# A change to a kernel

A Trainium2 kernel in raw Bass. Each change is traced through the code before it is run; then its result is given, and at the end why.

## The inputs

From the reference program:

~~~python
kernel_name = 'mk_xattn_ffn_d1_seqx_r8_01d8c2'
~~~

The reference program's inputs, by name, type and shape:

~~~text
x: float32 [1, 1024, 128]
ctx_1024: float32 [1, 6404, 128]
L0_xattn_Wk: float32 [128, 128]
L0_xattn_Wv: float32 [128, 128]
L0_xattn_bv: float32 [128]
L0_xattn_Wq: float32 [128, 128]
L0_xattn_bq: float32 [128]
L0_xattn_Wo: float32 [128, 128]
L0_xattn_bo: float32 [128]
L0_ffn_wqkv: float32 [2, 128, 1536]
L0_ffn_q_scale: float32 [2, 64]
L0_ffn_k_scale: float32 [2, 64]
L0_ffn_wo: float32 [2, 512, 128]
L0_ffn_ln_g: float32 [2, 128]
L0_ffn_ln_b: float32 [2, 128]
L0_ffn_w1: float32 [2, 128, 682]
L0_ffn_b1: float32 [2, 682]
L0_ffn_w2: float32 [2, 341, 128]
L0_ffn_b2: float32 [2, 128]
~~~

## The kernel

This version passes the check below. Parts that the changes do not touch are left out, as marked.

~~~python
from contextlib import ExitStack
import numpy as np
import concourse.bass as bass
from concourse import mybir
ALU = mybir.AluOpType
ACT = mybir.ActivationFunctionType
AX_X = mybir.AxisListType.X
F32 = mybir.dt.float32
F32R = mybir.dt.float32r
P = 128
MASKED = -1e30
class Shapes:
# ... lines 13 to 19 left out
def shape_constants(n, heads_dim, window):
# ... lines 21 to 27 left out
    scale = base[None, :] ** power[:, None]
    scale = np.concatenate([scale, scale], axis=-1)
    cos, sin = np.cos(freqs), np.sin(freqs)
    sign = np.where(np.arange(heads_dim) < heads_dim // 2, -1.0, 1.0).astype(np.float32)
    rot = np.stack([np.stack([cos * scale, cos / scale], 1),
                    np.stack([sin * scale * sign, sin / scale * sign], 1)], 1)
# ... lines 34 to 38 left out
    ident = np.eye(P)
# ... lines 40 to 42 left out
    mats = np.stack([ident, down, edge], 1)
    return (np.ascontiguousarray(rot, np.float32), np.ascontiguousarray(mask, np.float32),
            np.ascontiguousarray(mats, np.float32))
def xattn_ffn_kernel(nc, x, ctx_1024, Wk, Wv, bv, Wq, bq, Wo, bo,
# ... lines 47 to 51 left out
    DEPTH = wqkv.shape[0]
    INNER = wqkv.shape[2] // 3
    HD = q_scale.shape[1]
    H = INNER // HD
    HID = sh.hid
    WIN = HD
    SCALE = float(1.0 / np.sqrt(np.float32(D)))
    QK_SCALE = 8.0
# ... lines 60 to 107 left out
    VS = 4
# ... lines 109 to 112 left out
    with ExitStack() as ctx:
        def sem(name):
            return ctx.enter_context(nc.semaphore(name))
        def sb(name, shape, dt=F32, stack=ctx):
            return stack.enter_context(nc.sbuf_tensor(name, shape, dt))
        psum = ctx.enter_context(nc.psum_tensor("psum", [P, 8, 512], F32))
# ... lines 119 to 121 left out
        ident, down, edge = mat[:, 0, :], mat[:, 1, :], mat[:, 2, :]
# ... lines 123 to 125 left out
        minus_half = sb("minus_half", [P, 2 * H])
# ... lines 127 to 161 left out
        ctx.enter_context(second)
        taken_bytes = [0]
        def f(name, shape, dt=F32):
            taken_bytes[0] += 4 * int(np.prod(shape[1:]))
            return sb(name, shape, dt, second)
        wqkv_sb = f("wqkv_sb", [P, DEPTH, 3 * INNER])
        rotl = f("rotl", [P, DEPTH, NT, 2, 2, HD])
        sc_b = f("sc_b", [P, 2, DEPTH, HD])
        mask = f("mask", [P, 2, WIN + P])
        mask_r = f("mask_r", [P, 2, WIN + P], F32R)
        ident_r = f("ident_r", [P, P], F32R)
        assert taken_bytes[0] <= 4 * 2 * NKEYS
        kTh = f("kTh", [P, H // 2, WIN + NT * P])
        hT0 = f("hT0", [P, WIN + NT * P + 4])
        qk = f("qk", [P, 2, H, HD])
        sq = f("sq", [P, 2 * H, HD])
# ... lines 178 to 186 stand in the diff
        hT = [hT0, f("hT1", [P, WIN + NT * P + 4])]
        wo_sb = f("wo_sb", [P, DEPTH, INNER // P, D])
        wbsb = f("wbsb", [P, DEPTH, 2 * HID])
        w2_sb = f("w2_sb", [P, DEPTH, NBLK, D])
        b1c = f("b1c", [P, DEPTH, 2, NBLK])
        lnc = f("lnc", [P, 2, DEPTH])
        v_prev = f("v_prev", [WIN, VS, INNER])
        mx = f("mx", [P, H])
        nb = f("nb", [P, 2, H])
        z = f("z", [P, 2, H])
        rz = f("rz", [P, H])
        prob = f("prob", [P, 2, H // 2, WIN + P])
        ptA = f("ptA", [P, 2, H // 2, P])
        ptB = f("ptB", [WIN, 2, H // 2, WIN])
        oT = f("oT", [P, INNER // P, P])
        y1 = [f(f"yatt{l}", [P, NT, D]) for l in range(DEPTH)]
# ... lines 203 to 213 left out
        ld_x, ld_w, ld_t, ld_m, ld_b = (sem(s) for s in ("ld_x", "ld_w", "ld_t", "ld_m", "ld_b"))
        LOADS = 5
        ld_c = [sem(f"ld_c{i}") for i in range(LOADS)]
        ld_s, ld_bq = sem("ld_s"), sem("ld_bq")
        stored = sem("stored")
        norm_parts = [slice(0, NT // 2), slice(NT // 2, NT), slice(0, NT - 2), slice(NT - 2, NT)]
        ld_qkv, ld_g, ld_k, ld_wo, ld_f = (sem(s) for s in ("ld_qkv", "ld_g", "ld_k", "ld_wo", "ld_f"))
        half_set = sem("half_set")
        dve_link, act_link, pool_link = sem("dve_link"), sem("act_link"), sem("pool_link")
        var_ready, rstd_ready, xn_ready = sem("var_ready"), sem("rstd_ready"), sem("xn_ready")
        pre_pe, pre_act = sem("pre_pe"), sem("pre_act")
        q_low, bvr_ready, bias_made = sem("q_low"), sem("bvr_ready"), sem("bias_made")
        x_turned, x_moved, q_made, q_high = sem("x_turned"), sem("x_moved"), sem("q_made"), sem("q_high")
        ct_ready, ct_high, ct_low = sem("ct_ready"), sem("ct_high"), sem("ct_low")
        vh_ready, vl_ready = sem("vh_ready"), sem("vl_ready")
        scores_ready, scores_moved = sem("scores_ready"), sem("scores_moved")
        max_ready, prob_ready = sem("max_ready"), sem("prob_ready")
        ring_ready, high_ready, ring_done = sem("ring_ready"), sem("high_ready"), sem("ring_done")
        pv_done, accb_ready, acc_read = sem("pv_done"), sem("accb_ready"), sem("acc_read")
        alpha_in, alpha_ready = sem("alpha_in"), sem("alpha_ready")
        last_made, last_read = sem("last_made"), sem("last_read")
        y0_ready = sem("y0_ready")
        x_out = sem("x_out")
        pads_set = sem("pads_set")
        rot_ready, ends_set, const_ready = sem("rot_ready"), sem("ends_set"), sem("const_ready")
# ... lines 239 to 246 stand in the diff
                             "a_wo", "a_y1"))
        m_left = sem("m_left")
        m_sh, m_h2, m_var, m_rs, m_hn, m_hT, m_h2T, m_w1, m_gelu, m_mid, m_w2, m_y = (
            sem(s) for s in ("m_sh", "m_h2", "m_var", "m_rs", "m_hn", "m_hT", "m_h2T", "m_w1", "m_gelu",
                             "m_mid", "m_w2", "m_y"))
        block = ctx.enter_context(nc.Block())
        x_tok = x.rearrange("a (t p) d -> p (a t) d", p=P)
        out_tok = out.rearrange("a (t p) d -> p (a t) d", p=P)
        ctx_whole = ctx_1024[0, 0:KT * P, :].rearrange("(p t) d -> p t d", p=P)
        piece = KT // LOADS
        FFN_LOADS = 2 + DEPTH * (3 * NBLK + 2)
        G_LOADS = 3 * DEPTH
        @block.sync
        def _(sp):
            sp.dma_start(x_sb[:, :, :], x_tok).then_inc(ld_x, 16)
            sp.dma_start(ident, mats[:, 0, :]).then_inc(ld_m, 16)
# ... lines 263 to 275 left out
            sp.dma_start(bob[:, :], bo.rearrange("(a d) -> a d", a=1).broadcast_to([P, D])).then_inc(ld_b, 16)
# ... lines 277 to 282 left out
            for l in range(DEPTH):
                sp.dma_start(rotl[:, l, :, :, :, :],
                             rot_tab.rearrange("p t (c k d) -> p t c k d", c=2, k=2)).then_inc(ld_g, 16)
                for i, s in enumerate((q_scale, k_scale)):
                    sp.dma_start(sc_b[:, i, l, :], s[l:l + 1, :].broadcast_to([P, HD])).then_inc(ld_g, 16)
# ... lines 288 to 302 left out
            for n in range(N_UNITS):
                sp.wait_ge(f_v_moved, n + 1)
                if n >= VS:
                    sp.wait_ge(a_o, 2 * (n - VS + 2))
                sp.dma_start(v_prev[:, n % VS, :], v_sb[WIN:2 * WIN, n % VS, :]).then_inc(f_vp[n % VS], 16)
# ... lines 308 to 315 left out
        def cross_tensor(pe):
            def turn_context(i):
                if i >= 4:
                    pe.wait_ge(ct_low, i - 3)
                for s_, t in enumerate(range(T_CT * i, min(T_CT * i + T_CT, KT + 1))):
                    b = psum[:, 4 + i % 4, s_ * P:(s_ + 1) * P]
                    if t < KT:
                        pe.wait_ge(ld_c[t // piece], 16)
                        m = pe.transpose(b, raw[:, t, :], ident)
                    else:
                        pe.wait_ge(ld_t, 16)
                        m = pe.transpose(b[:, 0:TAIL], rawt[0:TAIL, :], ident[0:TAIL, 0:TAIL])
                m.then_inc(ct_ready, 1)
            def turn_x(b):
                pe.wait_ge(xn_ready, b + 1)
                for t in range(4):
                    m = pe.transpose(psum[:, 2 + b, t * P:(t + 1) * P], y_sb[0][:, 4 * b + t, :], ident)
# ... lines 333 to 341 left out
            pe.transpose(psum[:, 0, 0:D], w4[:, 3, :], ident)
# ... lines 343 to 375 left out
            def turn(u, g):
# ... lines 377 to 381 left out
                for s, (c0, rows, _) in enumerate(group(h, g)):
                    for j in range(2):
                        m = pe.transpose(b[0:rows, s * 256 + j * P:s * 256 + (j + 1) * P],
                                         Sh[h][:, j, c0:c0 + rows], ident)
# ... lines 386 to 445 left out
        def is_unit(n):
            return 0 <= n < N_UNITS
# ... lines 448 to 452 left out
        for n in range(-2, LAST_STEP):
            own = [(kind, n + 2) for kind in ("yT", "q", "k", "v")] if is_unit(n + 2) else []
            following = [(kind, n + 1) for kind in ("qT", "kT")] if is_unit(n + 1) else []
# ... lines 456 to 464 left out
        taken = {"yT": f_hT, "q": f_q_moved, "k": f_k_moved, "v": f_v_moved, "qT": f_qT_moved, "kT": f_kT_moved,
                 "w2": m_y, "hn": m_h2T, "shift": m_h2}
        def front_bank(kind, n):
            return fat[kind, n] % 2
# ... lines 469 to 474 left out
        def turn_y(pe, n):
# ... lines 476 to 481 left out
            pe.transpose(b[:, 0:P], y_sb[l][:, t, :], ident).then_inc(f_yT, 1)
        def project(pe, n):
            l, t = place(n)
            if n == 0:
                pe.wait_ge(ld_qkv, 16)
            pe.wait_ge(f_hT, n + 1)
            h = hT[l][:, WIN + t * P:WIN + (t + 1) * P]
            for i, (kind, made) in enumerate((("q", f_q), ("k", f_k), ("v", f_v))):
                b = enter_front(pe, kind, n)
                pe.matmul(b[:, 0:INNER], h, wqkv_sb[:, l, i * INNER:(i + 1) * INNER], start=True, stop=True)\
                  .then_inc(made, 1)
        def turn_qk(pe, n):
            pe.wait_ge(f_rsum, n + 1)
            b = enter_front(pe, "qT", n)
            for a_ in range(H // 2):
                m = pe.transpose(b[:, a_ * P:(a_ + 1) * P],
                                 ra[:, n % 2, 0, 2 * a_:2 * a_ + 2, :].rearrange("p h d -> p (h d)"), ident)
            m.then_inc(f_qT, 1)
            pe.wait_ge(f_kn, n + 1)
# ... lines 501 to 507 stand in the diff
        def att_scores(pe, n, hg):
            l, t = place(n)
            pe.wait_ge(f_qT_moved, n + 1)
            pe.wait_ge(f_kT_moved, n + 1)
            if n == 0 and hg == 0:
                pe.wait_ge(const_ready, 2)
                pe.wait_ge(ends_set, 1)
            if n:
                pe.wait_ge(a_tA, 2 * (n - 1) + hg + 1)
                if moved_b(2 * (n - 1) + hg):
                    pe.wait_ge(a_tB, moved_b(2 * (n - 1) + hg))
            for b in range(2):
                pe.matmul(psum[:, 2 + 2 * hg + b, 0:2 * (WIN + P)].rearrange("p (h k) -> p h k", h=2), ident_r[:, :],
                          mask_r[:, min(t, 1), :].unsqueeze(1).broadcast_to([P, 2, WIN + P]), start=True, stop=False)
            for e in range(2):
                pr = 2 * hg + e
                for b in range(2):
                    rows = slice(b * HD, (b + 1) * HD)
# ... lines 526 to 528 left out
        def att_turn(pe, n, hg):
            l, t = place(n)
            pe.wait_ge(a_pn, 2 * n + hg + 1)
            for e in range(H // 2):
                m = pe.transpose(psum[:, 2 + 2 * hg, e * P:(e + 1) * P], prob[:, hg, e, WIN:WIN + P], ident)
            m.then_inc(a_t, 1)
            if t:
                for e in range(H // 2):
                    m = pe.transpose(psum[0:WIN, 3 + 2 * hg, e * WIN:(e + 1) * WIN], prob[0:WIN, hg, e, 0:WIN],
                                     ident[0:WIN, 0:WIN])
                m.then_inc(a_tb, 1)
        def att_weigh(pe, n, hg):
            l, t = place(n)
            i = 2 * n + hg
            pe.wait_ge(a_tA, i + 1)
            pe.wait_ge(f_v_moved, n + 1)
            if t:
                pe.wait_ge(a_tB, moved_b(i))
                pe.wait_ge(f_vp[(n - 1) % VS], 16 * ((n - 1) // VS + 1))
            if hg == 0 and n:
                pe.wait_ge(a_oTm, n)
            elif hg == 0:
                pe.wait_ge(accb_ready, UNITS)
            for pr in range(H // 4 * hg, H // 4 * (hg + 1)):
                heads = [(2 * pr + c, slice(c * HD, (c + 1) * HD)) for c in range(2)]
                for hd, rows in heads:
                    m = pe.matmul(psum[rows, 7, pr * P:(pr + 1) * P], v_sb[:, n % VS, hd * HD:(hd + 1) * HD],
                                  ptA[:, hg, hd % (H // 2), :], start=True, stop=not t, skip_group_check=True)
                if t:
                    for hd, rows in heads:
                        m = pe.matmul(psum[rows, 7, pr * P:pr * P + WIN], v_prev[:, (n - 1) % VS, hd * HD:(hd + 1) * HD],
                                      ptB[:, hg, hd % (H // 2), :], start=False, stop=True, skip_group_check=True)
            m.then_inc(a_o, 1)
        def out_proj(pe, n):
            l, t = place(n)
            if n == 0:
                pe.wait_ge(ld_wo, 16)
                pe.wait_ge(last_read, 1)
            else:
                pe.wait_ge(a_y1, n)
            pe.wait_ge(a_oTm, n + 1)
            for a_ in range(INNER // P):
                m = pe.matmul(psum[:, 6, 0:D], oT[:, a_, :], wo_sb[:, l, a_, :], start=(a_ == 0),
                              stop=(a_ == INNER // P - 1))
            m.then_inc(a_wo, 1)
        wborder = [(kind, b) for b in range(NBLK) for kind in (1, 0)]
        def shift(pe, k):
# ... lines 576 to 581 left out
            for s in range(GT):
                t = g * GT + s
                o = bank[:, s * HD:(s + 1) * HD]
                m = pe.matmul(o, down, y1[l][:, t, HD:D], start=True, stop=(t == 0), skip_group_check=True)
                if t:
                    m = pe.matmul(o, edge, y1[l][:, t - 1, HD:D], start=False, stop=True, skip_group_check=True)
            m.then_inc(m_sh, 1)
        def turn_hn(pe, k):
            pe.wait_ge(m_hn, k + 1)
            bank = enter_front(pe, "hn", k)
            for s in range(GT):
                m = pe.transpose(bank[:, s * P:(s + 1) * P], hn[:, s, :], ident)
# ... lines 594 to 606 left out
        def feed_out(pe, k):
            l = k // NG_F
            bank = enter_front(pe, "w2", k)
            pe.wait_ge(m_mid, (k + 1) * NBLK)
            for s in range(GT):
                for b, (c0, w) in enumerate(blk):
                    rows = w if b < NBLK - 1 else B2_ROW + 1
                    m = pe.matmul(bank[:, s * D:(s + 1) * D], mid[0:rows, b, s * P:(s + 1) * P], w2_sb[0:rows, l, b, :],
                                  start=(b == 0), stop=(b == NBLK - 1), skip_group_check=True)
            m.then_inc(m_w2, 1)
        @block.tensor
        def _(pe):
            cross_tensor(pe)
            for n in range(0, LAST_STEP):
                feed = group_from(n, 2) is not None
                if is_unit(n + 2) and not feed:
# ... lines 623 to 628 stand in the diff
                    feed_out(pe, group_from(n, 2))
                    if is_unit(n + 1):
                        turn_qk(pe, n + 1)
                if n == 0:
# ... lines 633 to 655 stand in the diff
        def _(act):
            def context_high(i):
                c0, w = 512 * i, min(512, NKEYS - 512 * i)
                act.wait_ge(ct_ready, i + 1)
                act.copy(keyT[:, 0, c0:c0 + w], psum[:, 4 + i % 4, 0:w]).then_inc(ct_high, 1)
            def move_x(b):
                act.wait_ge(x_turned, b + 1)
                act.copy(qT[:, b * 512:(b + 1) * 512], psum[:, 2 + b, :]).then_inc(x_moved, 1)
            def query_high(b):
                act.wait_ge(q_made, b + 1)
                act.activation(qh[:, 0, b * 512:(b + 1) * 512], psum[:, b, :], ACT.Identity, bias=bqk).then_inc(q_high, 1)
            def values_high(i):
                if i < LOADS:
                    act.wait_ge(ld_c[i], 16)
                    ts = slice(i * piece, (i + 1) * piece)
                    act.copy(vals[:, 0, ts, :], raw[:, ts, :]).then_inc(vh_ready, 1)
                else:
                    act.wait_ge(ld_t, 16)
                    act.copy(vals[0:TAIL, 0, KT, :], rawt[0:TAIL, :]).then_inc(vh_ready, 1)
            context_high(0)
            act.wait_ge(pre_pe, 1)
            act.copy(pre[:, :], psum[:, 0, 0:2 * D + 1]).then_inc(pre_act, 1)
            move_x(0)
            act.wait_ge(pre_pe, 2)
            act.copy(wvo[:, :], psum[:, 1, 0:D]).then_inc(pre_act, 1)
# ... lines 681 to 693 left out
            def high(u, g):
# ... lines 695 to 700 left out
                if all(r == P for _, r, _ in tiles):
                    w = len(tiles)
                    act.copy(turned[:, k % RING, 0:w, 0, :],
                             psum[:, 4 + at["T", u, g] % 2, 0:256 * w].rearrange("p (a b) -> p a b", b=256))\
                       .then_inc(high_ready, 1)
                else:
                    for s, (_, r, _) in enumerate(tiles):
                        m = act.copy(turned[0:r, k % RING, s, 0, :],
                                     psum[0:r, 4 + at["T", u, g] % 2, 256 * s:256 * (s + 1)])
                    m.then_inc(high_ready, 1)
            def expo(u, j, c):
# ... lines 712 to 714 left out
                s = Sh[h][:, j, c0:c0 + sum(widths)]
                act.activation(s, s, ACT.Exp, bias=nmax[:, u, j:j + 1],
                               accum_out=zpart[:, u, j, c:c + 1]).then_inc(prob_ready, 1)
            def acc_b(u):
                act.wait_ge(pv_done, (u + 1) * NG)
                if u:
                    act.wait_ge(acc_read, u)
                act.copy(accb[:, :], psum[:, 7, 0:256]).then_inc(accb_ready, 1)
            def alphas(p):
                act.wait_ge(alpha_in, p + 1)
                act.activation(al[:, :, :], al[:, :, :], ACT.Exp).then_inc(alpha_ready, 1)
            def key_move(n):
                act.wait_ge(f_k, n + 1)
                if n:
                    act.wait_ge(f_ra, n)
# ... lines 730 to 735 stand in the diff
                if n:
                    act.wait_ge(f_ss, n)
                act.activation(sq[:, :, :], qk[:, :, :, :].rearrange("p k h d -> p (k h) d"), ACT.Square).then_inc(f_sq, 1)
            def qk_turned(n):
                l, t = place(n)
                act.wait_ge(f_qT, n + 1)
                if n >= 2:
                    act.wait_ge(a_s, 2 * (n - 1))
                act.copy(qTh[:, n % 2, :, :], psum[:, front_bank("qT", n), :].rearrange("p (a t) -> p a t", t=P))\
                   .then_inc(f_qT_moved, 1)
                act.wait_ge(f_kT, n + 1)
                if n >= NT:
                    act.wait_ge(a_s, 2 * min(n - NT + 2, NT))
                c = WIN + t * P
                act.copy(kTh[:, :, c:c + P], psum[:, front_bank("kT", n), :].rearrange("p (a t) -> p a t", t=P))\
                   .then_inc(f_kT_moved, 1)
            def probs(n, hg):
                i = 2 * n + hg
                act.wait_ge(a_nb, i + 1)
                if i >= 2:
                    act.wait_ge(a_t, i - 1)
                    if moved_b(i - 2):
                        act.wait_ge(a_tb, moved_b(i - 2))
                if n >= 2 and hg == 0:
                    act.wait_ge(a_pn, 2 * (n - 1))
                for e in range(H // 2):
# ... lines 762 to 768 stand in the diff
                i = 2 * n + hg
                act.wait_ge(a_t, i + 1)
                if i >= 2:
                    act.wait_ge(a_o, i - 1)
                act.copy(ptA[:, hg, :, :], psum[:, 2 + 2 * hg, :].rearrange("p (a t) -> p a t", t=P)).then_inc(a_tA, 1)
            def o_turned(n):
                act.wait_ge(a_o, 2 * n + 2)
                if n:
                    act.wait_ge(a_wo, n)
                act.copy(oT[:, :, :], psum[:, 7, :].rearrange("p (a t) -> p a t", t=P)).then_inc(a_oTm, 1)
            def shifted(k):
                act.wait_ge(m_sh, k + 1)
                if k:
                    act.wait_ge(m_hn, k)
                act.copy(h2[:, :, HD:D], psum[:, front_bank("shift", k), 0:GT * HD].rearrange("p (s d) -> p s d", d=HD))\
                   .then_inc(m_h2, 1)
            def hn_turned(k):
# ... lines 786 to 789 left out
                act.activation(h2T[:, :], psum[:, front_bank("hn", k), :], ACT.Identity, bias=lnc[:, 1, l:l + 1],
                               scale=lnc[:, 0, l:l + 1]).then_inc(m_h2T, 1)
            def gates(k):
                l = k // NG_F
                act.activation(warm[:, :], minus_half[0:1, 0:1], ACT.Gelu)
                if k:
                    act.wait_ge(m_mid, k * NBLK)
                for b, (c0, w) in enumerate(blk):
                    act.wait_ge(m_w1, 2 * NBLK * k + 2 * b + 1)
                    act.activation(gl[0:w, b, :], psum[0:w, 6, :], ACT.Gelu,
                                   bias=b1c[0:w, l, 1, b:b + 1]).then_inc(m_gelu, 1)
            for j, c in exp_steps.values():
                expo(0, j, c)
            for u in range(UNITS):
                for g in range(NG):
                    high(u, g)
                    if g in exp_late:
                        expo(u, *exp_late[g])
                    if g in exp_steps and u + 1 < UNITS:
                        expo(u + 1, *exp_steps[g])
                    if g == 4 and merges_at(u) is not None:
                        alphas(merges_at(u))
# ... lines 812 to 821 stand in the diff
                            qk_turned(0)
                acc_b(u)
            for n in range(0, LAST_STEP):
                feed = group_from(n, 2) is not None
                if is_unit(n - 1):
                    o_turned(n - 1)
                if feed:
                    gates(group_from(n, 2))
                if is_unit(n):
# ... lines 831 to 836 stand in the diff
                    probs(n, 1)
# ... lines 838 to 847 stand in the diff
                    squares(n + 2)
                if group_from(n, 0) is not None:
                    shifted(group_from(n, 0))
        @block.gpsimd
        def _(pool):
            pool.memset(minus_half[:, :], -0.5).then_inc(half_set, 1)
            pool.wait_ge(half_set, 1)
            def powers(i, tiles):
                pool.wait_ge(var_ready, i + 1)
                pool.tensor_tensor(rstd[:, tiles, 0], rstd[:, tiles, 0], minus_half[:, tiles], ALU.pow).then_inc(rstd_ready, 1)
            powers(0, norm_parts[0])
            powers(1, norm_parts[1])
            for i in range(LOADS):
                ts = slice(i * piece, (i + 1) * piece)
                pool.wait_ge(vh_ready, i + 1)
                pool.tensor_tensor(vals[:, 1, ts, :], raw[:, ts, :], vals[:, 0, ts, :].bitcast(F32), ALU.subtract)\
                    .then_inc(vl_ready, 1)
            pool.wait_ge(vh_ready, LOADS + 1)
            pool.tensor_tensor(vals[0:TAIL, 1, KT, :], rawt[0:TAIL, :], vals[0:TAIL, 0, KT, :].bitcast(F32),
                               ALU.subtract).then_inc(vl_ready, 1)
            powers(2, norm_parts[2])
            pool.wait_ge(ld_k, 16)
# ... lines 870 to 875 stand in the diff
                    r = rotl[:, l, :, 0, k, :]
                    m = pool.tensor_tensor(r, r, sc_b[:, k, l, :].unsqueeze(1).broadcast_to([P, NT, HD]), ALU.mult)
                    for e in range(2):
                        r = rotl[:, l, :, 1, k, e * hh:(e + 1) * hh]
                        m = pool.tensor_tensor(r, r, sc_b[:, k, l, (1 - e) * hh:(2 - e) * hh].unsqueeze(1)
                                               .broadcast_to([P, NT, hh]), ALU.mult)
                m.then_inc(rot_ready, 1)
            def rotate(n):
                l, t = place(n)
                if t == 0:
                    pool.wait_ge(rot_ready, l + 1)
                pool.wait_ge(f_q_moved, n + 1)
                pool.wait_ge(f_k_moved, n + 1)
                if n:
                    pool.wait_ge(f_rsum, n)
                for e in range(2):
                    m = pool.tensor_tensor(rb[:, :, :, e * hh:(e + 1) * hh], qk[:, :, :, (1 - e) * hh:(2 - e) * hh],
                                           rotl[:, l, t, 1, :, e * hh:(e + 1) * hh].unsqueeze(2).broadcast_to([P, 2, H, hh]),
                                           ALU.mult)
                m.then_inc(f_rb, 1)
                pool.wait_ge(f_rb, n + 1)
# ... lines 897 to 905 stand in the diff
                if k:
                    pool.wait_ge(m_hn, k)
                pool.tensor_copy(h2[:, :, 0:HD], y1[l][:, g * GT:(g + 1) * GT, 0:HD]).then_inc(m_left, 1)
                pool.wait_ge(m_var, k + 1)
                pool.tensor_tensor(frs[:, :], fve[:, :], minus_half[:, 0:GT], ALU.pow).then_inc(m_rs, 1)
            for n in range(-2, LAST_STEP):
                if is_unit(n + 2):
                    rotate(n + 2)
                if n == 1:
                    powers(3, norm_parts[3])
                if group_from(n, 0) is not None:
                    left_half(group_from(n, 0))
        @block.vector
        def _(dve):
            links = [0]
# ... lines 921 to 937 left out
            def normalise(i, ts=None):
                dve.wait_ge(rstd_ready, i + 1)
                for t in range(NT)[norm_parts[i]] if ts is None else ts:
                    m = dve.tensor_scalar(y_sb[0][:, t, :], x_sb[:, t, :], mv[:, t, 0:1], rstd[:, t, 0:1],
                                          ALU.subtract, ALU.mult)
# ... lines 943 to 957 left out
            dve.tensor_copy(bvr[:, :], bvc[:, 0:1].broadcast_to([P, P])).then_inc(bvr_ready, 1)
# ... lines 959 to 970 left out
            def move_scores(u, j, c):
# ... lines 972 to 980 left out
                if wa == wb:
                    dve.tensor_scalar(S[:, j, c0:c0 + 2 * wa].rearrange("p (a b) -> p a b", a=2),
                                      psum[:, 2 * (k % 2):2 * (k % 2) + 2, 0:wa], SCALE, None, ALU.mult, ALU.max,
                                      accum_out=cmax[:, u, j, c:c + 1]).then_inc(scores_moved, 1)
                    dve.wait_ge(scores_moved, k + 1)
                else:
                    link(dve.tensor_scalar(S[:, j, c0:c0 + wa], psum[:, 2 * (k % 2), 0:wa], SCALE, None, ALU.mult,
                                           ALU.max, accum_out=cmax[:, u, j, c:c + 1]))
                    dve.tensor_scalar(S[:, j, c0 + wa:c0 + wa + wb], psum[:, 2 * (k % 2) + 1, 0:wb], SCALE,
                                      cmax[:, u, j, c:c + 1], ALU.mult, ALU.max,
                                      accum_out=cmax[:, u, j, c:c + 1]).then_inc(scores_moved, 1)
                    dve.wait_ge(scores_moved, k + 1)
                if c == CH - 1:
                    link(dve.tensor_reduce(nmax[:, u, j:j + 1], cmax[:, u, j, :], AX_X, ALU.max))
                    dve.tensor_scalar(nmax[:, u, j:j + 1], nmax[:, u, j:j + 1], -1.0, None, ALU.mult).then_inc(max_ready, 1)
# ... lines 996 to 1034 left out
            def merge_weights(p):
# ... lines 1036 to 1041 left out
                link(dve.tensor_tensor(zs[:, :, :], zs[:, :, :], al[:, :, :], ALU.mult))
                link(dve.tensor_tensor(zt[:, :], zs[:, 0, :], zs[:, 1, :], ALU.add))
                link(dve.reciprocal(zt[:, :], zt[:, :]))
                for j in range(2):
                    m = dve.tensor_scalar(al[:, :, j], al[:, :, j], zt[:, j:j + 1], None, ALU.mult)
                link(m)
            def merge(p, h):
                for j in range(2):
                    m = dve.scalar_tensor_tensor(x_sb[:, 2 * p + j, :], oh[:, h, j, :], al[:, h, j:j + 1],
                                                 x_sb[:, 2 * p + j, :], ALU.mult, ALU.add)
                link(m)
            hh = HD // 2
            def h_turn(n):
                l, t = place(n)
                dve.wait_ge(f_yT, n + 1)
                c = WIN + t * P
                dve.tensor_copy(hT[l][0:HD, c:c + P], psum[0:HD, front_bank("yT", n), 0:P])
                dve.tensor_copy(hT[l][HD:D, c + 1:c + 1 + P], psum[HD:D, front_bank("yT", n), 0:P]).then_inc(f_hT, 1)
            def query_move(n):
                dve.wait_ge(f_q, n + 1)
                if n:
                    dve.wait_ge(f_sq, n)
                    dve.wait_ge(f_ra, n)
# ... lines 1065 to 1076 stand in the diff
                    dve.wait_ge(rot_ready, l + 1)
                dve.wait_ge(f_q_moved, n + 1)
# ... lines 1079 to 1085 stand in the diff
                dve.wait_ge(f_sq, n + 1)
                if n:
# ... lines 1088 to 1105 stand in the diff
                q = H // 2
                if i >= 4:
                    dve.wait_ge(a_p, i - 3)
# ... lines 1109 to 1117 stand in the diff
                if t:
                    dve.wait_ge(a_tb, moved_b(2 * n + hg))
                    if n >= 2:
                        dve.wait_ge(a_o, 2 * (n - 1) + hg + 1)
                    dve.tensor_copy(ptB[:, hg, :, :], psum[0:WIN, 3 + 2 * hg, 0:H // 2 * WIN].rearrange("p (a t) -> p a t", t=WIN))\
                       .then_inc(a_tB, 1)
            def p_norm(n, hg):
                q = H // 2
                heads = slice(hg * q, (hg + 1) * q)
                dve.wait_ge(a_p, 2 * n + hg + 1)
                link(dve.reciprocal(rz[:, heads], z[:, n % 2, heads]))
                for e in range(q):
                    m = dve.tensor_scalar(prob[:, hg, e, :], prob[:, hg, e, :], rz[:, hg * q + e:hg * q + e + 1], None,
                                          ALU.mult)
                m.then_inc(a_pn, 1)
            def add_att(n):
# ... lines 1134 to 1148 left out
            def group_norm(k):
# ... lines 1150 to 1152 left out
                for s in range(GT):
                    m = dve.tensor_scalar(hn[:, s, :], h2[:, s, :], fmv[:, s, 0:1], frs[:, s:s + 1],
                                          ALU.subtract, ALU.mult)
                m.then_inc(m_hn, 1)
                dve.wait_ge(m_hn, k + 1)
            def gated(k):
# ... lines 1159 to 1161 left out
                for b, (c0, w) in enumerate(blk):
                    dve.wait_ge(m_gelu, k * NBLK + b + 1)
                    dve.wait_ge(m_w1, 2 * NBLK * k + 2 * b + 2)
                    dve.scalar_tensor_tensor(mid[0:w, b, :], psum[0:w, 7, :],
                                             b1c[0:w, l, 0, b:b + 1], gl[0:w, b, :], ALU.add, ALU.mult).then_inc(m_mid, 1)
            def add_feed(k):
                l, g = divmod(k, NG_F)
                ts = slice(g * GT, (g + 1) * GT)
                fed = psum[:, front_bank("w2", k), :].rearrange("p (s d) -> p s d", d=D)
# ... lines 1171 to 1182 left out
            for u in range(UNITS):
                for g in range(NG):
                    low(u, g)
                    if u == 0 and g == 9:
                        link(dve.tensor_tensor(x_sb[:, :, :], x_sb[:, :, :],
                                               bob[:, :].unsqueeze(1).broadcast_to([P, NT, D]), ALU.add))
# ... lines 1189 to 1198 left out
                        move_scores(u + 1, *divmod(SC_STEP[g], CH))
                    if u == UNITS - 2:
                        if g == 8:
                            link(channel_sums(range(0, 4)))
                        if g == 11:
                            link(channel_sums(range(4, NT - 2)))
                            norm_stats(2, sums=False)
                    if u == UNITS - 1:
                        if g == 0:
                            link(dve.memset(hT[0][:, 0:WIN + 1], 0.0))
                        if g == 1:
                            dve.memset(kTh[:, :, 0:WIN], 0.0).then_inc(ends_set, 1)
                        if g < PAIRS - 1:
                            normalise(2, (2 * g, 2 * g + 1)).then_inc(y0_ready, 1)
                        if g == 2:
# ... lines 1214 to 1220 stand in the diff
                            rotate(0)
                        if g == 8:
                            square_sums(0)
# ... lines 1224 to 1236 stand in the diff
            dve.memset(w2_sb[HID_PAD:P, :, NBLK - 1, :], 0.0).then_inc(pads_set, 1)
            link(dve.memset(mid[HID_PAD:P, NBLK - 1, :], 0.0))
            link(dve.memset(mid[B2_ROW:B2_ROW + 1, NBLK - 1, :], 1.0))
            for n in range(0, LAST_STEP):
                feed = group_from(n, 2) is not None
                if is_unit(n + 2) and not feed:
                    h_turn(n + 2)
                if is_unit(n):
# ... lines 1245 to 1253 stand in the diff
                    query_move(n + 2)
                if is_unit(n):
# ... lines 1256 to 1266 stand in the diff
                    h_turn(n + 2)
                if is_unit(n):
                    turned_b(n, 0)
# ... lines 1270 to 1286 stand in the diff
                if n == 1:
                    merge(PAIRS - 1, 1)
                    norm_stats(3)
                if n == 2:
                    normalise(3).then_inc(y0_ready, 1)
_INS = ['x', 'ctx_1024', 'L0_xattn_Wk', 'L0_xattn_Wv', 'L0_xattn_bv', 'L0_xattn_Wq', 'L0_xattn_bq', 'L0_xattn_Wo',
        'L0_xattn_bo', 'L0_ffn_wqkv', 'L0_ffn_q_scale', 'L0_ffn_k_scale', 'L0_ffn_wo', 'L0_ffn_ln_g', 'L0_ffn_ln_b',
        'L0_ffn_w1', 'L0_ffn_b1', 'L0_ffn_w2', 'L0_ffn_b2']
_OUTS = [((1, 1024, 128), 'float32')]
def kernel(**inputs):
    import numpy as _np
    import concourse.bacc as _bacc
    from concourse import mybir as _mybir
    from concourse.bass_utils import run_bass_kernel_spmd as _run
    nc = _bacc.Bacc("TRN2", target_bir_lowering=False, num_devices=1)
# ... lines 1302 to 1315 left out
~~~

## The check

Each version is built for the chip and then run in the instruction-level simulator with its race detector on. The run must end, and the outputs must be finite and agree with the reference within bounds. A version can fail by a data race, a semaphore race, a deadlock, NaN or inf, wrong values, a read of memory that it has not written, or a refusal by the build. The simulator fills memory that was never written with NaN and refuses most reads of bytes that still belong to an earlier tile.

## Change 1, to the kernel above

~~~diff
--- before.py
+++ after.py
@@ -178,9 +178,7 @@
         ra = f("ra", [P, 2, 2, H, HD])
         rb = f("rb", [P, 2, H, HD])
         ss = f("ss", [P, 2 * H])
-        rinv = f("rinv", [P, 2, 2 * H])
-        r8 = f("r8", [P, 3, H])
-        kn = f("kn", [P, H, HD])
+        rinv = f("rinv", [P, 3, 2 * H])
         qTh = f("qTh", [P, 2, H // 2, P])
         v_sb = f("v_sb", [P, VS, INNER])
         assert taken_bytes[0] <= EARLY, (taken_bytes[0], EARLY)
@@ -239,8 +237,8 @@
         f_yT, f_hT, f_q, f_k, f_v, f_q_moved, f_k_moved, f_v_moved = (
             sem(s) for s in ("f_yT", "f_hT", "f_q", "f_k", "f_v", "f_q_moved", "f_k_moved", "f_v_moved"))
         f_vp = [sem(f"f_vp{i}") for i in range(VS)]
-        f_sq, f_ss, f_rinv, f_ra, f_rb, f_rsum, f_kn, f_r8 = (
-            sem(s) for s in ("f_sq", "f_ss", "f_rinv", "f_ra", "f_rb", "f_rsum", "f_kn", "f_r8"))
+        f_sq, f_ss, f_rinv, f_ra, f_rb, f_rsum, f_kn = (
+            sem(s) for s in ("f_sq", "f_ss", "f_rinv", "f_ra", "f_rb", "f_rsum", "f_kn"))
         f_qT, f_kT, f_qT_moved, f_kT_moved = (sem(s) for s in ("f_qT", "f_kT", "f_qT_moved", "f_kT_moved"))
         a_s, a_nb, a_p, a_t, a_tb, a_tA, a_tB, a_o, a_pn, a_oTm, a_wo, a_y1 = (
             sem(s) for s in ("a_s", "a_nb", "a_p", "a_t", "a_tb", "a_tA", "a_tB", "a_o", "a_pn", "a_oTm",
@@ -501,7 +499,7 @@
             b = enter_front(pe, "kT", n)
             for a_ in range(H // 2):
                 m = pe.transpose(b[:, a_ * P:(a_ + 1) * P],
-                                 kn[:, 2 * a_:2 * a_ + 2, :].rearrange("p h d -> p (h d)"), ident)
+                                 ra[:, n % 2, 1, 2 * a_:2 * a_ + 2, :].rearrange("p h d -> p (h d)"), ident)
             m.then_inc(f_kT, 1)
         def moved_b(i):
             return sum(k // 2 % NT > 0 for k in range(i + 1))
@@ -623,6 +621,9 @@
                     turn_y(pe, n + 2)
                 if is_unit(n):
                     att_scores(pe, n, 0)
+                if is_unit(n - 1):
+                    att_weigh(pe, n - 1, 1)
+                if is_unit(n):
                     att_scores(pe, n, 1)
                 if feed:
                     hidden(pe, group_from(n, 2))
@@ -633,23 +634,21 @@
                     last_output(pe)
                 if is_unit(n + 2) and not feed:
                     project(pe, n + 2)
-                if is_unit(n - 1):
-                    out_proj(pe, n - 1)
                 if is_unit(n + 2) and feed:
                     turn_y(pe, n + 2)
                 if is_unit(n):
                     att_turn(pe, n, 0)
                 if is_unit(n + 1) and not feed:
                     turn_qk(pe, n + 1)
-                if is_unit(n):
-                    att_turn(pe, n, 1)
+                if is_unit(n - 1):
+                    out_proj(pe, n - 1)
                 if is_unit(n + 2) and feed:
                     project(pe, n + 2)
+                if is_unit(n):
+                    att_weigh(pe, n, 0)
+                    att_turn(pe, n, 1)
                 if group_from(n, 1) is not None:
                     turn_hn(pe, group_from(n, 1))
-                if is_unit(n):
-                    att_weigh(pe, n, 0)
-                    att_weigh(pe, n, 1)
                 if group_from(n, 0) is not None:
                     shift(pe, group_from(n, 0))
         @block.scalar
@@ -730,6 +729,12 @@
                     act.wait_ge(f_rb, n)
                 act.copy(qk[:, 1, :, :], psum[:, front_bank("k", n), :].rearrange("p (h d) -> p h d", h=H))\
                    .then_inc(f_k_moved, 1)
+            def value_move(n):
+                act.wait_ge(f_v, n + 1)
+                if n >= VS:
+                    act.wait_ge(a_o, 2 * (n - VS + 1))
+                    act.wait_ge(f_vp[n % VS], 16 * (n // VS))
+                act.copy(v_sb[:, n % VS, :], psum[:, front_bank("v", n), :]).then_inc(f_v_moved, 1)
             def squares(n):
                 act.wait_ge(f_q_moved, n + 1)
                 act.wait_ge(f_k_moved, n + 1)
@@ -762,7 +767,7 @@
                     hd = hg * (H // 2) + e
                     m = act.activation(prob[:, hg, e, :],
                                        psum[:, 2 + 2 * hg + e % 2, (e // 2) * (WIN + P):(e // 2 + 1) * (WIN + P)],
-                                       ACT.Exp, bias=nb[:, n % 2, hd:hd + 1], scale=r8[:, n % 3, hd:hd + 1],
+                                       ACT.Exp, bias=nb[:, n % 2, hd:hd + 1], scale=rinv[:, n % 3, hd:hd + 1],
                                        accum_out=z[:, n % 2, hd:hd + 1])
                 m.then_inc(a_p, 1)
             def turned_a(n, hg):
@@ -812,10 +817,12 @@
                     if u == UNITS - 1:
                         if g == 4:
                             key_move(0)
+                            value_move(0)
                         if g == 5:
                             squares(0)
                         if g == 9:
                             key_move(1)
+                            value_move(1)
                         if g == 10:
                             squares(1)
                         if g == 12:
@@ -831,6 +838,7 @@
                     probs(n, 0)
                 if is_unit(n + 2) and not feed:
                     key_move(n + 2)
+                    value_move(n + 2)
                 if is_unit(n + 1) and feed:
                     qk_turned(n + 1)
                 if is_unit(n):
@@ -838,10 +846,11 @@
                     turned_a(n, 0)
                 if is_unit(n + 1) and not feed:
                     qk_turned(n + 1)
+                if is_unit(n + 2) and feed:
+                    key_move(n + 2)
+                    value_move(n + 2)
                 if is_unit(n):
                     turned_a(n, 1)
-                if is_unit(n + 2) and feed:
-                    key_move(n + 2)
                 if group_from(n, 1) is not None:
                     hn_turned(group_from(n, 1))
                 if is_unit(n + 2):
@@ -870,6 +879,8 @@
             pool.tensor_copy(mask_r[:, :, :], mask[:, :, :]).then_inc(const_ready, 1)
             pool.tensor_copy(ident_r[:, :], ident).then_inc(const_ready, 1)
             pool.wait_ge(ld_g, 16 * G_LOADS)
+            pool.tensor_scalar(sc_b[:, 0, :, :], sc_b[:, 0, :, :], QK_SCALE, None, ALU.mult).then_inc(pool_link, 1)
+            pool.wait_ge(pool_link, 1)
             hh = HD // 2
             for l in range(DEPTH):
                 for k in range(2):
@@ -897,9 +908,13 @@
                 pool.wait_ge(f_ra, n + 1)
                 pool.tensor_tensor(ra[:, n % 2, :, :, :], ra[:, n % 2, :, :, :], rb[:, :, :, :], ALU.add).then_inc(f_rsum, 1)
                 pool.wait_ge(f_ss, n + 1)
-                if n >= 2:
-                    pool.wait_ge(f_kn, n - 1)
-                pool.tensor_tensor(rinv[:, n % 2, :], ss[:, :], minus_half[:, :], ALU.pow).then_inc(f_rinv, 1)
+                if n >= 3:
+                    pool.wait_ge(a_p, 2 * (n - 2))
+                pool.tensor_tensor(rinv[:, n % 3, :], ss[:, :], minus_half[:, :], ALU.pow).then_inc(f_rinv, 1)
+                pool.wait_ge(f_rsum, n + 1)
+                pool.wait_ge(f_rinv, n + 1)
+                pool.tensor_tensor(ra[:, n % 2, 1, :, :], ra[:, n % 2, 1, :, :],
+                                   rinv[:, n % 3, H:2 * H].unsqueeze(2).broadcast_to([P, H, HD]), ALU.mult).then_inc(f_kn, 1)
             def left_half(k):
                 l, g = divmod(k, NG_F)
                 pool.wait_ge(a_y1, (k + 1) * GT)
@@ -1065,12 +1080,6 @@
                     dve.wait_ge(f_rb, n)
                 dve.tensor_copy(qk[:, 0, :, :], psum[:, front_bank("q", n), :].rearrange("p (h d) -> p h d", h=H))\
                    .then_inc(f_q_moved, 1)
-            def value_move(n):
-                dve.wait_ge(f_v, n + 1)
-                if n >= VS:
-                    dve.wait_ge(a_o, 2 * (n - VS + 1))
-                    dve.wait_ge(f_vp[n % VS], 16 * (n // VS))
-                dve.tensor_copy(v_sb[:, n % VS, :], psum[:, front_bank("v", n), :]).then_inc(f_v_moved, 1)
             def rotate(n):
                 l, t = place(n)
                 if t == 0:
@@ -1079,7 +1088,7 @@
                 dve.wait_ge(f_k_moved, n + 1)
                 if n >= 2:
                     dve.wait_ge(f_qT, n - 1)
-                    dve.wait_ge(f_kn, n - 1)
+                    dve.wait_ge(f_kT, n - 1)
                 dve.tensor_tensor(ra[:, n % 2, :, :, :], qk[:, :, :, :],
                                   rotl[:, l, t, 0, :, :].unsqueeze(2).broadcast_to([P, 2, H, HD]), ALU.mult).then_inc(f_ra, 1)
             def square_sums(n):
@@ -1088,18 +1097,6 @@
                     dve.wait_ge(f_rinv, n)
                 link(dve.tensor_reduce(ss[:, :], sq[:, :, :], AX_X, ALU.add))
                 dve.tensor_scalar(ss[:, :], ss[:, :], 1e-24, None, ALU.max).then_inc(f_ss, 1)
-            def query_factor(n):
-                dve.wait_ge(f_rinv, n + 1)
-                if n >= 3:
-                    dve.wait_ge(a_p, 2 * (n - 2))
-                dve.tensor_scalar(r8[:, n % 3, :], rinv[:, n % 2, 0:H], QK_SCALE, None, ALU.mult).then_inc(f_r8, 1)
-            def key_norm(n):
-                dve.wait_ge(f_rinv, n + 1)
-                dve.wait_ge(f_rsum, n + 1)
-                if n:
-                    dve.wait_ge(f_kT, n)
-                dve.tensor_tensor(kn[:, :, :], ra[:, n % 2, 1, :, :],
-                                  rinv[:, n % 2, H:2 * H].unsqueeze(2).broadcast_to([P, H, HD]), ALU.mult).then_inc(f_kn, 1)
             def maxima(n, hg):
                 i = 2 * n + hg
                 dve.wait_ge(a_s, i + 1)
@@ -1109,9 +1106,9 @@
                 link(dve.tensor_reduce(mx[:, hg * q:(hg + 1) * q].rearrange("p (e b) -> p b e", b=2),
                                        psum[:, 2 + 2 * hg:4 + 2 * hg, 0:2 * (WIN + P)].rearrange("p a (h k) -> p a h k", h=2),
                                        AX_X, ALU.max))
-                dve.wait_ge(f_r8, n + 1)
+                dve.wait_ge(f_rinv, n + 1)
                 dve.scalar_tensor_tensor(nb[:, n % 2, hg * q:(hg + 1) * q], mx[:, hg * q:(hg + 1) * q], -1.0,
-                                         r8[:, n % 3, hg * q:(hg + 1) * q], ALU.mult, ALU.mult).then_inc(a_nb, 1)
+                                         rinv[:, n % 3, hg * q:(hg + 1) * q], ALU.mult, ALU.mult).then_inc(a_nb, 1)
                 dve.wait_ge(a_nb, i + 1)
             def turned_b(n, hg):
                 l, t = place(n)
@@ -1214,7 +1211,6 @@
                             h_turn(0)
                         if g == 4:
                             query_move(0)
-                            value_move(0)
                         if g == 5:
                             h_turn(1)
                         if g == 6:
@@ -1224,13 +1220,10 @@
                         if g == 9:
                             query_move(1)
                         if g == 10:
-                            value_move(1)
                             merge_weights(PAIRS - 1)
                         if g == 11:
                             rotate(1)
                         if g == 12:
-                            query_factor(0)
-                            key_norm(0)
                             square_sums(1)
                 acc_a(u)
             link(dve.memset(hT[1][:, 0:WIN + 1], 0.0))
@@ -1245,9 +1238,6 @@
                     maxima(n, 0)
                     maxima(n, 1)
                 if feed:
-                    if is_unit(n + 1):
-                        query_factor(n + 1)
-                        key_norm(n + 1)
                     gated(group_from(n, 2))
                     add_feed(group_from(n, 2))
                 if is_unit(n + 2) and not feed:
@@ -1256,11 +1246,6 @@
                     p_norm(n, 0)
                 if group_from(n, 1) is not None:
                     group_stats(group_from(n, 1))
-                if is_unit(n + 1) and not feed:
-                    query_factor(n + 1)
-                    key_norm(n + 1)
-                if is_unit(n + 2) and not feed:
-                    value_move(n + 2)
                 if is_unit(n - 1):
                     add_att(n - 1)
                 if is_unit(n + 2) and feed:
@@ -1270,17 +1255,14 @@
                     p_norm(n, 1)
                 if group_from(n, 1) is not None:
                     group_norm(group_from(n, 1))
-                if is_unit(n) and feed:
-                    turned_b(n, 1)
                 if is_unit(n + 2) and feed:
                     query_move(n + 2)
-                    value_move(n + 2)
                 if is_unit(n + 2):
                     rotate(n + 2)
-                if is_unit(n) and not feed:
-                    turned_b(n, 1)
                 if is_unit(n + 2):
                     square_sums(n + 2)
+                if is_unit(n):
+                    turned_b(n, 1)
                 if n == 0:
                     move_output(UNITS - 1)
                     merge(PAIRS - 1, 0)
~~~

### Trace

1. Hunks in order.
- Buffers: `rinv` grows to `[P, 3, 2 * H]`; `r8` and `kn` go, so later `f()` tensors sit lower. Semaphore `f_r8` goes.
- `turn_qk` reads `ra[:, n % 2, 1]` instead of `kn`.
- PE: `att_weigh(n-1, 1)` now sits between the two `att_scores` of step n; `out_proj(n-1)` after `turn_qk`; `att_weigh(n, 0)` before `att_turn(n, 1)`, after the feed-step `project`.
- ACT: takes `value_move`; `probs` scales by `rinv[:, n % 3]`; feed-step `key_move` precedes `turned_a(n, 1)`.
- Pool: multiplies `sc_b[:, 0]` by 8 under `pool_link`; `rotate` adds the key normalisation and increments `f_kn`.
- DVE: `value_move`, `query_factor`, `key_norm` go; `rotate` waits on `f_kT`; `maxima` uses `rinv`; `turned_b(n, 1)` moves after `square_sums`.

2. Does the factor 8 survive? Formerly `r8 = 8 * rinv`. Now `sc_b[:, 0, :, :]` is multiplied by `QK_SCALE` before the `rotl` loops, and both the cosine entry and the two sine halves for k = 0 multiply by `sc_b[:, k, l, ...]`. The rotated query is 8 times larger, while `ss` comes from unrotated `qk`. Maximum and bias scale together: `nb = -mx * rinv`. The exponent is the same. The mask is scaled by 8 less, but -1e30 still dominates for any sensible norm.

3. Order around the scaling: `pool.wait_ge(ld_g, 16 * G_LOADS)` with `G_LOADS = 3 * DEPTH` covers all loads of `rotl` and `sc_b`. The increment of `pool_link` is followed by `wait_ge(pool_link, 1)`; the printed Pool block increments it nowhere else. All operands are fp32 SBUF, so the Pool engine's lack of PSUM access, which the Trainium skill states, is respected by the scaling and the key product.

4. Who orders the in-place key product? Pool increments `f_rsum` on the add and `f_rinv` on the power, then waits both for n + 1 before writing `ra[:, n % 2, 1]`. PE's query transposes touch half 0 and wait `f_rsum`; the key transposes wait `f_kn` n + 1. For n = 2, DVE `rotate` rewrites slot 0 after `f_qT >= 1` and `f_kT >= 1`, which are unit 0's transposes; `f_kT` follows `f_kn`, so Pool's write is covered too. For n = 9 both waits are 8, unit 7, the same slot. That matches.

5. `rinv` ring of three. Writing n = 3 into slot 0 waits `a_p >= 2`, both `probs` of unit 0. For n = 7 it waits 10, both of unit 4. DVE's reads precede `a_nb`, which precedes `probs`. Pool's own read of slot 0 by unit 0 is earlier than `f_kn` of unit 0, and DVE's `rotate(3)` waits `f_kT >= 2`, giving order through `f_ra`. `maxima` waits `f_rinv` n + 1, and ACT inherits that through `a_nb`. First reads are of written bytes.

6. `value_move` on ACT. It is the only printed incrementer of `f_v_moved`. For n = 4 it waits `a_o >= 2` (both weighings of unit 0, old owner of slot 0) and `f_vp[0] >= 16` (its DMA out). For unit 7 it waits `a_o >= 8` and `f_vp[3] >= 16`. The delayed `att_weigh(n, 1)` does not break this, since two increments per unit are still counted. SP rewrites `v_prev` for unit n after `a_o >= 2(n-2)`, which covers unit n-3, the last reader. Fine.

7. Can ACT block in the prologue? `value_move(0)` at g = 4 needs V from `project(0)`, whose bank is likely q's, freed by DVE `query_move(0)` at DVE's g = 4. ACT issues `high(u, 4)` before it, so `low(u, 4)` is not starved. At g = 9, DVE's `query_move(1)` needs `f_sq >= 1`, issued by ACT at g = 5, and `f_ra >= 1` from DVE g = 6. Nothing printed on DVE up to there needs ACT past these moves. The position of `project` in the cross phase is left out, but `key_move` already awaited the same call's K. This closes on the printed lines.

8. Ordinary step n without feed. PE: `turn_y(n+2)`, scores(n,0), weigh(n-1,1), scores(n,1), `project(n+2)`, turn(n,0), `turn_qk(n+1)`, `out_proj(n-1)`, weigh(n,0), turn(n,1). Weigh(n-1,1) needs `a_tA >= 2n` and `a_tB` from the end of step n-1 on ACT and DVE. ACT starts step n with `o_turned(n-1)`, waiting `a_o >= 2n`, supplied by that weighing before any need of step n's `probs`. `project` V needs DVE's `query_move(n+2)`, after two `maxima`, whose scores are already issued. `turn_qk` needs K and V moved on ACT, which stand right after `probs(n, 0)`. DVE's `add_att(n-1)` waits `out_proj`, behind turn(n,0), which needs only `p_norm(n, 0)`, earlier on DVE. Weigh(n,0) needs `turned_a(n, 0)` and `turned_b(n, 0)`, neither needing turn(n,1). No cycle.

9. Feed step. PE: scores and the weighing, `hidden`, `feed_out`, `turn_qk`, `turn_y`, turn(n,0), `out_proj`, `project(n+2)`, weigh(n,0), turn(n,1). `project` now runs before turn(n,1), so could V wait on something behind it? `query_move(n+2)` on DVE now precedes `turned_b(n, 1)`, so it needs only `turned_b(n, 0)`, `p_norm(n, 1)` and `group_norm`. ACT's `key_move` and `value_move` now precede `turned_a(n, 1)`. `square_sums` needs `squares`, behind `turned_a(n, 1)`; PE supplies that from turn(n,1), which does not need the later `turned_b(n, 1)`. That copy then serves weigh(n,1) in step n+1. The moves are consistent as a set.

10. Pool's progress: `rotate(n+2)` sits after `left_half` of step n-1, which waits `m_var` from DVE's `group_stats` in step n. Do DVE's instructions before it need unit n+2's Pool results? `query_move(n+2)` waits `f_ra` n+2 (unit n+1), and `turn_qk(n+1)` needs `rotate(n+1)`, already before that `left_half`. Good.

11. Bank 7: weigh(n,0) waits `a_oTm >= n`; weigh(n,1) writes other columns after it, and no printed matmul to bank 7 comes between. The Trainium skill says `first_mm` clears the bits of a whole bank on the written quadrants, so an open group would be at risk; here each pair's `start=False` matmuls follow its starts directly, and finished data is not cleared. `hidden` also uses banks 6 and 7, its waits left out; it still follows both weighings of n-1 and precedes `out_proj(n-1)`, as before. `feed_out` waits `m_mid` before weigh(n,0).
The last unit N: at step N, weigh(N-1,1) runs under `is_unit(n - 1)`, before `out_proj(N-1)`.

12. `ptA[:, 1]` reuse waits `a_o >= 2n`, weigh(n-1,1); `ptB` waits `2(n-1)+hg+1`, likewise. Scores(n+1,1) wait `a_tB` before rewriting bank 5. Front-bank order (yT, q, k, v, qT, kT) is unchanged in both kinds of step, and `taken` still names `f_v_moved`.

13. Space falls: `kn` and `r8` outweigh the `rinv` growth. Later overlay tensors move lower, over older cross-phase bytes; the region layout and some load waits are left out. The EARLY assertion only gets easier. A printed conflict is not found.

14. Weighing: no printed line yields a race, missing producer or cycle. The riskiest new access is Pool's in-place key product in `ra`, closed by `dve.wait_ge(f_kT, n - 1)` before the slot's next write and `f_kn` before PE's read. The remaining doubt is the lowered overlay and the unseen cross phase. A pass is forecast.

Verdict before the run: it passes the check (chance of passing: 83 in 100).

### Result

The version passed the check.

## Why change 1 passed

A near version deadlocked:

~~~text
DeadlockException: Deadlock detected!
simulate(): machine quiescent with 9 timeline(s) still parked — deadlock:
  Core 0: DVE waits for PE, PE waits for DVE.
  Core 0: DVE is stuck at I-6254 (EventSemaphore, just before kernel.py:1119): a_tb (Sem186) is 11 and must be >= 12. PE I-2629 (Matmult, kernel.py:535) would add 1, but comes 18 instructions after I-2607, where PE is stuck; 16 more instructions would add to it.
  Core 0: PE is stuck at I-2607 (Matmult, kernel.py:489): f_q_moved (Sem164) is 8 and must be >= 9. DVE I-6260 (TensorCopy, kernel.py:1081) would add 1, but comes 4 instructions after I-6254, where DVE is stuck; 7 more instructions would add to it.
[cut]
~~~

From that version to this one:

~~~diff
--- before.py
+++ after.py
@@ -847,9 +847,9 @@
                 if is_unit(n + 1) and not feed:
                     qk_turned(n + 1)
-                if is_unit(n):
-                    turned_a(n, 1)
                 if is_unit(n + 2) and feed:
                     key_move(n + 2)
                     value_move(n + 2)
+                if is_unit(n):
+                    turned_a(n, 1)
                 if group_from(n, 1) is not None:
                     hn_turned(group_from(n, 1))
@@ -1256,6 +1256,4 @@
                 if group_from(n, 1) is not None:
                     group_norm(group_from(n, 1))
-                if is_unit(n) and feed:
-                    turned_b(n, 1)
                 if is_unit(n + 2) and feed:
                     query_move(n + 2)
@@ -1264,5 +1262,5 @@
                 if is_unit(n + 2):
                     square_sums(n + 2)
-                if is_unit(n) and not feed:
+                if is_unit(n):
                     turned_b(n, 1)
                 if n == 0:
~~~

The weak place is a feed step. PE now runs `project(pe, n + 2)` before `att_turn(pe, n, 1)`. In `project`, a later product enters q's front bank, so PE cannot pass until DVE's `query_move(n + 2)` increments `f_q_moved`.

The near version's DVE, in feed steps, ran `turned_b(n, 1)` before `query_move(n + 2)`. Its message fits n = 6. `moved_b(13)` is 12, two for each of units 1 to 6, so DVE waits for `a_tb` 12, which `att_turn(6, 1)` gives. PE stands earlier, in `project(8)`, needing `f_q_moved` 9, which `query_move(8)` gives. Each increment lies behind the other engine's wait.

Here `turned_b(n, 1)` stands after `query_move`, `rotate` and `square_sums` in every step, so `f_q_moved` arrives first. `square_sums(n + 2)` closes no new cycle: `f_sq` comes from ACT after `turned_a(n, 1)` and, in a step that has one, `hn_turned`; these need `att_turn(n, 1)` and `turn_hn`, whose own printed waits, `a_pn` and `m_hn`, are met by `p_norm(n, 1)` and `group_norm`, both earlier on DVE.

The kernel before the change kept `turned_b(n, 1)` before `query_move` in feed steps safely, because PE issued `att_turn(pe, n, 1)` ahead of the feed-step `project`. The rule, from the code and the message: an in-order queue stuck at a wait withholds its later increments.

On a chip. No chip run of this version is shown, and a pass in the simulator leaves that open.

The trace in hindsight. Step 9 decided it: it asks whether V waits on something behind it and answers with "`query_move(n+2)` on DVE now precedes `turned_b(n, 1)`", the order that breaks the cycle in the near version's message.

One phrase there is false: "needs only `turned_b(n, 0)`, `p_norm(n, 1)` and `group_norm`". `query_move(n + 2)` also waits on `f_q`, `f_sq`, `f_ra` and `f_rb`; step 10 takes up `f_ra`. Step 12's order "(yT, q, k, v, qT, kT)" holds only for ordinary steps: in a feed step PE issues `turn_qk` before `turn_y` and `project`, as step 9 lists. That the order is unchanged by the diff is true for both.

Steps 7, 11, 12 and 13 leaned on left-out lines: the cross-phase place of `project`, `hidden`'s waits, the front-bank table and the overlay layout. The pass settles these for the simulated run. The message also fits step 7's "likely" that V takes q's bank.

To carry over. When work is reordered on one in-order queue, walk each moved wait together with every increment queued behind it, on both engines and in each kind of loop step, to see that the two engines' releases do not each lie behind the other's wait.
